# Dense/gather block split of passes 2 and 3, and the SBUF overlay that depends on it

A Trainium2 kernel in raw Bass, reviewed for correctness before it was run.

## The reference

~~~python
import numpy as np
import jax
import jax.numpy as jnp
def _softmax(x, axis=-1):
    return jax.nn.softmax(x, axis=axis)
def _gelu(x):
    return jax.nn.gelu(x, approximate=True)
def _silu(x):
    return jax.nn.silu(x)
def _sigmoid(x):
    return jax.nn.sigmoid(x)
def _layernorm(x, axis=-1, eps=1e-05):
    m = jnp.mean(x, axis=axis, keepdims=True)
    v = jnp.var(x, axis=axis, keepdims=True)
    return (x - m) / jnp.sqrt(v + eps)
def _scatter_add(tgt, idx, src, axis=0):
    return tgt.at[idx].add(src)
def _segment_sum(src, seg, n):
    return jax.ops.segment_sum(src, seg, n)
kernel_name = 'mk_gnn_resnorm_d4_gnn_r16_0c8bf1'
def setup_inputs(seed: int=0):
    np.random.seed(seed)
    _w = jnp.asarray
    def _rec_inputs():
        import jax
        import jax.numpy as jnp
        _gk = jax.random.key(seed)
        x = -0.0003713 + 1 * jax.random.normal(jax.random.fold_in(_gk, 1), (6250, 256), jnp.float32)
        _s = jax.random.randint(jax.random.fold_in(_gk, 2), (50000,), 0, 6250, jnp.int32)
        _d = jax.random.randint(jax.random.fold_in(_gk, 3), (50000,), 0, 6250, jnp.int32)
        _loop = jnp.arange(6250, dtype=jnp.int32)
        src = jnp.concatenate([_s, _d, _loop])
        dst = jnp.concatenate([_d, _s, _loop])
        _o = jnp.argsort(dst, stable=True)
        src = src[_o]
        dst = dst[_o]
        edge_weight = jax.random.uniform(jax.random.fold_in(_gk, 12), (106250,), jnp.float32, 0.0, 0.999999)
        return (x, src, dst, edge_weight)
    x, src, dst, edge_weight = _rec_inputs()
    def _L0_gnn_setup():
        import jax, jax.numpy as jnp
        import numpy as np
        N, IN_CH, HEADS, OUT_CH, E = (3125, 256, 4, 64, 50000)
        key = jax.random.key(seed)
        k1, k2, k3, k4, k5 = jax.random.split(key, 5)
        x = jax.random.normal(k1, (N, IN_CH), dtype=jnp.float32)
        edge_index = jax.random.randint(k2, (2, E), 0, N, dtype=jnp.int64)
        bw = float(np.sqrt(6.0 / (IN_CH + HEADS * OUT_CH)))
        ba = float(np.sqrt(6.0 / (HEADS + OUT_CH)))
        weight = jax.random.uniform(k3, (IN_CH, HEADS * OUT_CH), jnp.float32, -bw, bw)
        attn_l = jax.random.uniform(k4, (HEADS, OUT_CH), jnp.float32, -ba, ba)
        attn_r = jax.random.uniform(k5, (HEADS, OUT_CH), jnp.float32, -ba, ba)
        return {'x': x, 'edge_index': edge_index, 'weight': weight, 'attn_l': attn_l, 'attn_r': attn_r}
    _L0_gnn_all = _L0_gnn_setup()
    _L0_gnn_in = {k: v for k, v in _L0_gnn_all.items() if k in ('weight', 'attn_l', 'attn_r')}
    del _L0_gnn_all
    def _L1_gnn_setup():
        import jax, jax.numpy as jnp
        import numpy as np
        N_NODES = 3125
        key = jax.random.key(seed)
        k1, k2, k3 = jax.random.split(key, 3)
        x = jax.random.normal(k1, (N_NODES, 256), dtype=jnp.float32)
        W = jax.random.normal(k2, (256, 256), dtype=jnp.float32) * (1.0 / np.sqrt(256))
        edge_index = jax.random.randint(k3, (2, 100000), 0, N_NODES, dtype=jnp.int64)
        return {'x': x, 'W': W, 'edge_index': edge_index}
    _L1_gnn_all = _L1_gnn_setup()
    _L1_gnn_in = {k: v for k, v in _L1_gnn_all.items() if k in ('W',)}
    del _L1_gnn_all
    def _L2_gnn_setup():
        import jax, jax.numpy as jnp
        import numpy as np
        N_NODES = 3125
        N_EDGES = 100000
        D = 256
        def gcn_layer(x, row, col, w, W, b, n):
            x = x @ W
            deg = jax.ops.segment_sum(w, col, num_segments=n)
            dinv = jnp.where(deg > 0, jax.lax.rsqrt(deg), jnp.zeros((), x.dtype))
            norm = dinv[row] * w * dinv[col]
            out = jax.ops.segment_sum(norm[:, None] * x[row], col, num_segments=n)
            return out + b
        key = jax.random.key(seed)
        ks = jax.random.split(key, 6)
        X = jax.random.normal(ks[0], (N_NODES, D), dtype=jnp.float32)
        edge_index = jax.random.randint(ks[1], (2, N_EDGES), 0, N_NODES, dtype=jnp.int64)
        edge_weight = jax.random.uniform(ks[2], (N_EDGES,), dtype=jnp.float32)
        scale = 1.0 / np.sqrt(D)
        W1 = jax.random.normal(ks[3], (D, D), dtype=jnp.float32) * scale
        b1 = jnp.zeros((D,), dtype=jnp.float32)
        W2 = jax.random.normal(ks[4], (D, D), dtype=jnp.float32) * scale
        b2 = jnp.zeros((D,), dtype=jnp.float32)
        return {'X': X, 'edge_index': edge_index, 'edge_weight': edge_weight, 'W1': W1, 'b1': b1, 'W2': W2, 'b2': b2}
    _L2_gnn_all = _L2_gnn_setup()
    _L2_gnn_in = {k: v for k, v in _L2_gnn_all.items() if k in ('W1', 'b1', 'W2', 'b2')}
    del _L2_gnn_all
    def _L3_gnn_setup():
        import jax, jax.numpy as jnp
        import numpy as np
        key = jax.random.key(seed)
        k1, k2, k3 = jax.random.split(key, 3)
        N, E, D_IN, D_OUT = (6250, 200000, 256, 256)
        x = jax.random.normal(k1, (N, D_IN), dtype=jnp.float32)
        W = jax.random.normal(k2, (D_OUT, D_IN), dtype=jnp.float32) * (1.0 / np.sqrt(D_IN))
        edge_index = jax.random.randint(k3, (2, E), 0, N, dtype=jnp.int32)
        return {'x': x, 'W': W, 'edge_index': edge_index}
    _L3_gnn_all = _L3_gnn_setup()
    _L3_gnn_in = {k: v for k, v in _L3_gnn_all.items() if k in ('W',)}
    del _L3_gnn_all
    return {'x': x, 'src': src, 'dst': dst, 'edge_weight': edge_weight, 'L0_gnn_weight': _L0_gnn_in['weight'], 'L0_gnn_attn_l': _L0_gnn_in['attn_l'], 'L0_gnn_attn_r': _L0_gnn_in['attn_r'], 'L1_gnn_W': _L1_gnn_in['W'], 'L2_gnn_W1': _L2_gnn_in['W1'], 'L2_gnn_b1': _L2_gnn_in['b1'], 'L2_gnn_W2': _L2_gnn_in['W2'], 'L2_gnn_b2': _L2_gnn_in['b2'], 'L3_gnn_W': _L3_gnn_in['W']}
def reference(x, src, dst, edge_weight, L0_gnn_weight, L0_gnn_attn_l, L0_gnn_attn_r, L1_gnn_W, L2_gnn_W1, L2_gnn_b1, L2_gnn_W2, L2_gnn_b2, L3_gnn_W):
    import jax
    import jax.numpy as jnp
    def _L0_gnn_ref(x, edge_index, weight, attn_l, attn_r):
        import jax, jax.numpy as jnp
        import numpy as np
        N, IN_CH, HEADS, OUT_CH, E = (3125, 256, 4, 64, 50000)
        heads, out_ch = attn_l.shape
        n = x.shape[0]
        xt = jnp.matmul(x, weight).reshape(-1, heads, out_ch)
        row, col = (edge_index[0], edge_index[1])
        alpha_l = jnp.einsum('ehd,hd->eh', xt[row], attn_l)
        alpha_r = jnp.einsum('ehd,hd->eh', xt[col], attn_r)
        alpha = jax.nn.softmax(jax.nn.leaky_relu(alpha_l + alpha_r, 0.01), axis=1)
        tmp = jnp.einsum('nh,nhd->nd', alpha[:n], xt[col[:n]])
        out = jnp.broadcast_to(tmp[:, None, :], (n, heads, out_ch))
        return out.reshape(n, heads * out_ch)
    def _L1_gnn_ref(x, W, edge_index):
        import jax, jax.numpy as jnp
        import numpy as np
        N_NODES = 3125
        N = x.shape[0]
        src, dst = (edge_index[0], edge_index[1])
        h = x @ W
        deg = jax.ops.segment_sum(jnp.ones_like(dst, dtype=h.dtype), dst, num_segments=N)
        deg_inv_sqrt = jnp.where(deg > 0, jax.lax.rsqrt(jnp.maximum(deg, 1)), 0.0)
        norm = deg_inv_sqrt[src] * deg_inv_sqrt[dst]
        msgs = h[src] * norm[:, None]
        out = jax.ops.segment_sum(msgs, dst, num_segments=N)
        return out
    def _L2_gnn_ref(X, edge_index, edge_weight, W1, b1, W2, b2):
        import jax, jax.numpy as jnp
        import numpy as np
        N_NODES = 3125
        N_EDGES = 100000
        D = 256
        def gcn_layer(x, row, col, w, W, b, n):
            x = x @ W
            deg = jax.ops.segment_sum(w, col, num_segments=n)
            dinv = jnp.where(deg > 0, jax.lax.rsqrt(deg), jnp.zeros((), x.dtype))
            norm = dinv[row] * w * dinv[col]
            out = jax.ops.segment_sum(norm[:, None] * x[row], col, num_segments=n)
            return out + b
        n = X.shape[0]
        loop = jnp.arange(n, dtype=edge_index.dtype)
        row = jnp.concatenate([edge_index[0], loop])
        col = jnp.concatenate([edge_index[1], loop])
        w = jnp.concatenate([edge_weight, jnp.ones((n,), X.dtype)])
        h = jax.nn.relu(gcn_layer(X, row, col, w, W1, b1, n))
        h = jax.nn.relu(gcn_layer(h, row, col, w, W2, b2, n))
        return h
    def _L3_gnn_ref(x, W, edge_index):
        import jax, jax.numpy as jnp
        import numpy as np
        N = x.shape[0]
        loops = jnp.arange(N, dtype=edge_index.dtype)
        src = jnp.concatenate([edge_index[0], loops])
        dst = jnp.concatenate([edge_index[1], loops])
        deg = jax.ops.segment_sum(jnp.ones_like(src, dtype=x.dtype), src, num_segments=N)
        deg_rsqrt = jax.lax.rsqrt(deg)
        vals = deg_rsqrt[src] * deg_rsqrt[dst]
        h = x @ W.T
        msgs = vals[:, None] * h[dst]
        out = jax.ops.segment_sum(msgs, src, num_segments=N)
        return out
    edge_index = jnp.stack([src, dst])
    x = _layernorm(x + _L0_gnn_ref(x, edge_index, L0_gnn_weight, L0_gnn_attn_l, L0_gnn_attn_r), axis=-1)
    x = _layernorm(x + _L1_gnn_ref(x, L1_gnn_W, edge_index), axis=-1)
    x = _layernorm(x + _L2_gnn_ref(x, edge_index, edge_weight, L2_gnn_W1, L2_gnn_b1, L2_gnn_W2, L2_gnn_b2), axis=-1)
    x = _layernorm(x + _L3_gnn_ref(x, L3_gnn_W, edge_index), axis=-1)
    return x
_drawn_inputs = setup_inputs
def setup_inputs(seed=0):
    import zlib
    import numpy as np
    out = dict(_drawn_inputs(seed))
    spreads = {'L2_gnn_b1': (0.0, 0.1), 'L2_gnn_b2': (0.0, 0.1)}
    factors = {}
    for name, (base, spread) in spreads.items():
        noise = np.random.default_rng([zlib.crc32(name.encode()), seed]).standard_normal(out[name].shape)
        drawn = base * np.exp(spread * noise) if base else spread * noise
        out[name] = jnp.asarray(drawn.astype(out[name].dtype))
    for name, factor in factors.items():
        out[name] = (out[name] * factor).astype(out[name].dtype)
    return out
~~~

## The kernel before

This version passed the check below.

Parts that the change does not touch are left out, as marked.

~~~python
from contextlib import ExitStack
import concourse.bass as bass
from concourse import mybir
F32 = mybir.dt.float32
F32R = mybir.dt.float32r
BF16 = mybir.dt.bfloat16
I32 = mybir.dt.int32
U32 = mybir.dt.uint32
ALU = mybir.AluOpType
ACT = mybir.ActivationFunctionType
AX = mybir.AxisListType
N, D, E = 6250, 256, 106250
P = 128
NBK = 49
LAST = N - (NBK - 1) * P
EC = 831
ETAIL = E - (P - 1) * EC
NC = 18
HC = NC // 2
SPAN = NC * P
NK = NBK * NC
NPR = 25
NPOS = NPR + 1
ND = {2: 22, 3: 22}
NB0 = {p: NBK - n for p, n in ND.items()}
DN0 = {2: 0, 3: ND[2] * 7, 4: (ND[2] + ND[3]) * 7}
NDW = max(ND.values())
NBW = NBK - NDW
D1 = [1, 5, 9, 13, 17, 21]
GB1 = [b for b in range(NBK) if b not in D1]
G1 = {b: n for n, b in enumerate(GB1)}
PW = {b: i for i, b in enumerate([*range(NBW, NBK), *D1])}
NC1 = 13
PERM, FIRST_PAIR, LAST_PAIR = 9, 6, 6
NM1, HOT_AHEAD = 7, 4
CB, NB = 2, 4
NBT = (NPOS + CB - 1) // CB
AHEAD, LEAD, SLACK = {2: 6, 3: 26}, {2: 42, 3: 49}, {2: 10, 3: 24}
TAIL = 2
EPS = 1e-5
NG, NM, NX = 7, 4, 4
GB = 13
GROUPS = [0, 7, 14, 21, 28, 35, 42, 46, 49]
NGRP = len(GROUPS) - 1
GROUP_OF = [sum(b >= g for g in GROUPS[1:]) for b in range(NBK)]
DB = 7
NDEG = (EC + 7) // 8
ROW_AT, WINDOW_AT, TURN_AT = 3, 8, (11, 12, 13)
DIGIT_AT = (20, 21, 22, 23, 24, 25, 26)
DEGREE_AT, ROOT_AT = 31, 32
EARLY_AT = ((7, 14, 18), (20, 32, 34), (33, 39, 44), (34, 44, None), (39, None, None))
AMONG = {28 + 10 * x // 7: x for x in range(14)}
NRAW, SCALE_AT = 5, 38
NSG, PB_ = 13, 7
M0, NMP = 18, 6
MERGED = range(M0, M0 + NMP)
MB0, MB1 = 2 * M0, 2 * (M0 + NMP)
KEPT = [m_ for m_ in range(NSG) if 2 * m_ not in MERGED]
NKEPT = len(KEPT)
NCOL, NOWN = 25, 4
TAIL4 = 8
NG4, NM4, NR4 = 7, 3, 3
SELF = NCOL + NOWN
CAST_PARTS = [(0, 3), (3, 5), (5, 7)]
KEYS_AT = 11
NAW, NR = 4, 3
RINGS, HOTS = {2: 5, 3: 7}, {2: 8, 3: 10}
ROWS_BEFORE, HOTS_BEFORE, SUMS_LATER = {2: 3, 3: 4}, {1: HOT_AHEAD, 2: 2, 3: 3}, {2: 3, 3: 4}
CLOSE_BY = 24
FILL_C = 1
SG = 3
TW = 4
TG = [range(c, min(c + TW, NC)) for c in range(0, NC, TW)]
HEAD = (0, 1, 2, 5, 6, 3, 4)
HEAD_BLOCKS = [PB_ * i + j for i in HEAD for j in range(PB_)]
HEAD_PARTS = [range(0, 4), range(4, PB_)]
NHEAD = 2 * len(HEAD)
class Lane:
    def __init__(self, e):
        self.e, self.past = e, {}
    def wait_ge(self, sem, value):
        if value > self.past.get(sem, 0):
            self.past[sem] = value
            self.e.wait_ge(sem, value)
def rows_of(b):
    return LAST if b == NBK - 1 else P
def group(g):
    return slice(GROUPS[g], GROUPS[g + 1])
def by_due(steps):
    return sorted(steps, key=lambda x: x[0])
def follow_first(groups, blocks_before):
    V_, S_, T_ = [], [], []
    pos = 0
    def put(*step):
        nonlocal pos
        V_.append((pos, step))
        pos += 1
        return pos - 1
    ready = [(0, b) for b in range(blocks_before)]
    groups = list(groups)
    def open_(g):
        for i in range(3):
            k = put("soft", g, i)
        S_.append((k + 1, ("exp", g)))
    open_(groups[0])
    for n, g in enumerate(groups):
        blocks = list(range(GROUPS[g], GROUPS[g + 1]))
        for i in range(3, 6):
            put("soft", g, i)
        stages = ("mul", "mix", "sum", "stat", "aggr")
        for s in range(len(blocks) + len(stages) - 1):
            for j in reversed(range(len(stages))):
                if 0 <= s - j < len(blocks):
                    put(stages[j], blocks[s - j])
        k = put("norm", g, 0)
        S_.append((k + 1, ("root", g)))
        if n + 1 < len(groups):
            open_(groups[n + 1])
        for i in range(1, 6):
            k = put("norm", g, i)
        for i, b in enumerate(blocks):
            S_.append((k + 1 + i, ("normalize", b)))
            if blocks_before > 0:
                ready.append((k + 2 + i, b))
    k = 0
    for at_, b in ready:
        k = max(at_, k)
        T_.extend([(k, ("turn", b)), (k + 5, ("multiply", b))])
        S_.extend([(k + 1, ("turned", b)), (k + 6, ("table", b))])
        k += 4
    return by_due(V_), by_due(S_), by_due(T_)
EARLY = len(EARLY_AT)
LATE = range(GROUPS[EARLY], NBK)
BEHIND = [g for g, at_ in enumerate(EARLY_AT) if at_[2] is None]
SHARED = list(range(GROUPS[BEHIND[0]], NBK))[1::2]
def follow_late():
    V_, S_, T_ = [], [], []
    pos = 0
    def put(*step):
        nonlocal pos
        V_.append((pos, step))
        pos += 1
        return pos - 1
    for i in range(3):
        k = put("soft", EARLY, i)
    S_.append((4, ("exp", EARLY)))
    for n, g in enumerate(BEHIND):
        if EARLY_AT[g][1] is None:
            S_.append((8, ("root", g)))
        S_ += [(9 + 18 * n + 3 * i, ("normalize", b)) for i, b in enumerate(range(GROUPS[g], GROUPS[g + 1])) if b not in SHARED]
    for i in range(3, 6):
        put("soft", EARLY, i)
    ready = [(0, b) for b in range(len(AMONG), LATE[0])]
    stages = ("mul", "mix", "sum", "stat", "aggr")
    waiting = []
    def norm(g):
        for i in range(1, 6):
            k = put("norm", g, i)
        for i, b in enumerate(range(GROUPS[g], GROUPS[g + 1])):
            if b not in SHARED:
                S_.append((k + 1 + i, ("normalize", b)))
            ready.append((k + 3 + i, b))
    for s in range(len(LATE) + len(stages) - 1):
        for j in reversed(range(len(stages))):
            if 0 <= s - j < len(LATE):
                b = LATE[s - j]
                put(stages[j], b)
                if stages[j] == "aggr" and b + 1 in GROUPS:
                    k = put("norm", GROUP_OF[b], 0)
                    S_.append((k + 1, ("root", GROUP_OF[b])))
                    waiting.append((s + 2, GROUP_OF[b]))
        while waiting and waiting[0][0] <= s:
            norm(waiting.pop(0)[1])
    put("tops", 0)
    for _, g in waiting:
        norm(g)
    k = 0
    for at_, b in ready:
        k = max(at_, k)
        T_.extend([(k, ("turn", b)), (k + 4, ("multiply", b))])
        S_.extend([(k + 1, ("turned", b)), (k + 5, ("table", b))])
        k += 3
    S_ += [(k + 3, ("build", "dup", 0)), (k + 6, ("build", "totals", 0)), (k + 9, ("build", "cells", 0))]
    T_ += [(k + 5, ("build", "totals", 0)), (k + 6, ("build", "rank", 0)), (k + 7, ("build", "rank2", 0))]
    T_ += [(k + 8, ("build", "permute", 0, c)) for c in range(NC)]
    return by_due(V_), by_due(S_), by_due(T_)
BUILD0 = [("tops", 1), ("cellhot", 0), ("pieces",), ("pick", 0), ("pick2", 0), ("pack", 0), ("full", 0), ("over", 0), ("less", 0), ("slots", 0), ("load", 0),
          *(("place", 0, c) for c in range(0, NC, SG))]
FIRST = [follow_first([g], 0) for g in range(EARLY)] + [follow_late()]
def first_early():
    out = [[] for _ in range(NBK)]
    for g, (e, r, n) in enumerate(EARLY_AT):
        if r is not None:
            out[r].append(("root", g))
        out[e].append(("exp", g))
        if n is not None:
            for i, b in enumerate(range(GROUPS[g], GROUPS[g + 1])):
                out[min(n + i, NBK - 1)].append(("normalize", b))
    for b in range(NRAW):
        out[SCALE_AT + b].append(("scale", b))
    return out
FIRST_EARLY = first_early()
# ... lines 203 to 222 left out
def dense_of(p, k):
    return min(ND[p] * NBK, LEAD[p] + k * (ND[p] * NBK - LEAD[p]) // (chunks_of(p) - SLACK[p]))
def early_units(p, k):
    return min(AHEAD[3], TAIL * max(0, k + 1 - (chunks_of(2) - SLACK[2]))) if p == 2 else 0
# ... lines 227 to 230 left out
BORDER = build_order()
# ... lines 232 to 235 left out
PACE = pace()
# ... lines 237 to 240 left out
COLUMNS = columns()
COLUMNS_AT = {ks[-1] - NG + 1: i for i, ks in enumerate(COLUMNS) if i > 1}
# ... lines 243 to 256 left out
ORDER = {0: list(range(NBK)), **{p: [b for _, b in complete(p)] for p in (1, 2, 3)}}
PLACE = {p: {b: i for i, b in enumerate(order)} for p, order in ORDER.items()}
def follow_pass(p):
    V_, S_, T_ = [], [], []
# ... lines 261 to 301 left out
FOLLOW = [None] + [follow_pass(p) for p in (1, 2, 3)]
# ... lines 303 to 319 left out
BATCHES = [(i, batch) for i, b in enumerate(BORDER) for batch in batches_of(b)]
BATCH = {(BATCHES[n_][0], j): (n_, q) for n_ in range(len(BATCHES)) for q, j in enumerate(BATCHES[n_][1])}
PAIRED = [(i, j) for i, b in enumerate(BORDER) for j in positions_of(b) if pair_at(b, j) not in MERGED]
# ... lines 323 to 331 left out
PAIR_COUNT = numbered((i, j) for i, j in PAIRED if ends_bank(BORDER[i], j) or (plain(BORDER[i]) and ends_batch(i, j)))
COUNT_COUNT, WEIGH_COUNT = (numbered((i, j) for i, b in enumerate(BORDER) if dense(b) for j in range(NPOS) if ends_bank(b, j) or ends_batch(i, j))
# ... lines 334 to 352 left out
def build_steps():
    V_, S_, T_ = [], [], []
# ... lines 355 to 397 left out
BUILD = build_steps()
def head_steps():
    V_, S_, T_ = [], [], []
    end = chunks_of(3)
    k0 = min(k for k in range(end) if dense_of(3, k) >= ND[3] * NBK) + 2
    there = {b: d + 1 for d, (kind, b) in FOLLOW[3][1] if kind == "table"}
    k = 0
# ... lines 405 to 411 left out
HEAD_STEPS = head_steps()
# ... lines 413 to 443 left out
def general(nc, ctx, a, out, XS, TAB, settled):
    sb = lambda n, s, d=F32: ctx.enter_context(nc.sbuf_tensor(n, s, d))
    GX, GA = sb("GX", [P, NBK, D]), sb("GA", [P, NBK, D])
# ... lines 447 to 463 left out
    GP = [ctx.enter_context(nc.psum_tensor(f"GP{i}", [P, 512], F32)) for i in range(8)]
    s_gv, s_gp, s_ga, s_gi, s_gd, s_gz, s_gq, s_gs, s_go = (
        ctx.enter_context(nc.semaphore(f"s_g_{n}")) for n in ("v", "p", "a", "i", "d", "z", "q", "s", "o"))
    s_gg = {q: ctx.enter_context(nc.semaphore(f"s_g_g{q}")) for q in (1, 2, 3, 4)}
# ... lines 468 to 590 left out
    def tensor(e):
# ... lines 592 to 618 left out
        for q in (1, 2, 3, 4):
            for b in range(NBK):
# ... lines 621 to 627 left out
                e.wait_ge(s_gv, at["xT", q, b])
                W_ = gWt if q == 4 else gW[q - 1]
                e.matmul(GP[6][:, 0:D], gxT[:, 0, :], W_[:, 0, :], start=True, stop=False)
                e.matmul(GP[6][:, 0:D], gxT[:, 1, :], W_[:, 1, :], start=False, stop=True).then_inc(s_gp, 1)
            sums(("sum", q), gG, D)
    def gpsimd(e):
        e.wait_ge(s_gv, at["begin"])
        e.iota(giota[:, :], [[1, GB * P]], base=0, channel_multiplier=0, allow_small_or_imprecise_dtypes=True).then_inc(s_gi, 1)
        e.iota(gpid[:, :], [[1, 1]], base=0, channel_multiplier=1, allow_small_or_imprecise_dtypes=True).then_inc(s_gi, 1)
        e.memset(gone[:, :], 1.0).then_inc(s_gq, 1)
        for q in (1, 2, 3, 4):
            e.wait_ge(s_gs, 16 * NBK * q)
            e.wait_ge(s_gz, 16 * 4)
            for g in range(len(groups)):
                base = at[("sum", q), g]
                with e.Fori(0, EC) as i:
                    e.wait_ge(s_gv, i * 4 + (base + 3))
                    e.wait_ge(s_gq, i + (gg0[q] + g * EC + 1))
                    e.tensor_tensor(gseen[:, :], gone[:, :], gone[:, :], ALU.mult).then_inc(s_gq, 1)
                    e.indirect_dma_start(gG[:, :], None, TAB[q],
                                         bass.IndirectOffsetOnAxis(ap=gic[:, 0:1], axis=0)).then_inc(s_gg[q], 16)
    def sync(e):
        def dma(dst, src, s_):
            e.dma_start(dst, src).then_inc(s_, 16)
        e.wait_ge(s_gv, at["begin"])
        for t_, n_ in ((gki[0], "dst"), (gki[1], "src"), (gw, "edge_weight")):
            dma(t_[0:112, :], a[n_][0:112 * EC].rearrange("(p c) -> p c", c=EC), s_gd)
            dma(t_[112:127, :], a[n_][112 * EC:127 * EC].rearrange("(p c) -> p c", c=EC), s_gd)
            dma(t_[127:128, 0:ETAIL], a[n_][127 * EC:E].rearrange("(p c) -> p c", p=1), s_gd)
        dma(GX[:, :, :].rearrange("p b d -> p (b d)"), XS, s_gd)
        for t_, n_ in zip(gW, ("L1_gnn_W", "L2_gnn_W1", "L2_gnn_W2", "L3_gnn_W")):
            dma(t_[:, :, :], a[n_].rearrange("(t p) d -> p t d", p=P), s_gd)
        for t_, n_ in zip(gb, ("L2_gnn_b1", "L2_gnn_b2")):
            dma(t_[:, :], a[n_].rearrange("(o d) -> o d", o=1).to_broadcast([P, D]), s_gd)
        for q in (1, 2, 3, 4):
            dma(TAB[q][0:1, :], gz[0:1, 0:D], s_gz)
        for q in (1, 2, 3, 4):
            for b in range(NBK):
                e.wait_ge(s_gv, at["tab", q, b])
                dma(TAB[q][1 + b * P:1 + b * P + rows_of(b), :], GA[0:rows_of(b), b, :], s_gs)
        for b in range(NBK):
            e.wait_ge(s_gv, at["norm", 4, b])
            dma(out[b * P:b * P + rows_of(b), :], GX[0:rows_of(b), b, :], s_go)
        e.wait_ge(s_go, NBK * 16)
    return vector, scalar, tensor, gpsimd, sync
def program(nc, a, out):
    dr = lambda n, s, d=F32: nc.dram_tensor(n, s, d, kind="Internal").ap()
    TAB = [None] + [dr(f"T{i}", (N + 1, D)) for i in range(1, 5)]
    XS = dr("XS", (P, NBK * D))
    AT = dr("AT", (NSG, P, NBK * 512), BF16)
    AT0 = dr("AT0", (P, NBK * 512))
    AW = dr("AW", (NDW, P, 2 * NPR * P))
    with ExitStack() as ctx:
        flag = ctx.enter_context(nc.sbuf_tensor("flag", [1, 1], I32))
        named = {}
        def sem(n):
            if n not in named:
                named[n] = ctx.enter_context(nc.semaphore(n))
            return named[n]
        def tiles(stack):
            return lambda n, s, d=F32: stack.enter_context(nc.sbuf_tensor(n, s, d))
        whole = ExitStack()
        sb = tiles(whole)
        X = sb("X", [P, NBK, D])
        st, mv = sb("st", [P, NBK, 6]), sb("mv", [P, NBK, 2])
        q2 = sb("q2", [P, NBK, 2])
        rq = [sb(f"rq{i}", [P, NBK, 2]) for i in range(5)]
        nmr, dk = sb("nmr", [P, NBK]), sb("dk", [P, NBK])
        d1, d2, d3 = (sb(f"d{i}", [P, NBK]) for i in range(3))
        rstd = rq[4]
        bank = [whole.enter_context(nc.psum_tensor(f"PS{i}", [P, 512], F32)) for i in range(8)]
        PA, PT, PH, PR, PC = bank[0:2], bank[2], bank[3], bank[4], bank[5]
        PB = [bank[6], bank[7]]
        half = lambda t_, i: t_[:, (i % 2) * D:(i % 2 + 1) * D]
        bank1 = lambda b: PT if b in D1 else PA[G1[b] % 2]
        turns = lambda i: (PT, PA[1])[i % 2] if i < 3 * NBK else bank1(ORDER[1][i - 3 * NBK]) if i < 4 * NBK else PT
        projected = lambda p, b: (PH, PA[0])[b % 2] if p == 1 else bank1(b) if p == 2 else PH
        last = ExitStack()
        sb = tiles(last)
        HH = sb("HH", [P, 2, NBK, D], F32R)
        cr = [sb(f"cr{i}", [P, PB_, 512], F32R) for i in range(2)]
        br = [sb(f"br{i}", [P, PB_, 512], BF16) for i in range(3)]
        last.close()
        passes = ExitStack()
        sb = tiles(passes)
        H = sb("H", [P, NBK, D])
        rows4 = ExitStack()
        sb = tiles(rows4)
        H4 = sb("H4", [P, NBK, D])
        aw = [sb(f"aw{i}", [P, 7, P]) for i in range(NAW)]
        rows4.close()
        early = ExitStack()
        sb = tiles(early)
        win = sb("win", [P, 3, HC * P], I32)
        fst, rowi = sb("fst", [P, 2], I32), sb("rowi", [P, 1], U32)
        fstf, row98, o98, part, thr = (sb(n_, [P, 1]) for n_ in ("fstf", "row98", "o98", "part", "thr"))
        irep16 = sb("irep16", [P, 16, 6], BF16)
        dhb = [sb(f"dhb{i}", [P, 3 * DB, 16, 6], BF16) for i in range(2)]
        dha = [sb(f"dha{i}", [P, 3 * DB, 8, 6], BF16) for i in range(2)]
        adig, bdig = sb("adig", [P, NBK, NC], BF16), sb("bdig", [P, NBK, NC], BF16)
        ti = sb("ti", [P, NBK, NC], I32)
        pick8 = sb("pick8", [P, 8, P])
        mask6 = sb("mask6", [P, 8, 6])
        m6 = sb("m6", [P, DB, 48])
        dsum = sb("dsum", [P, NBK, 8])
        W1 = sb("Wt0", [P, 2, D])
        al, alb = sb("al", [P, NBK, 4]), sb("alb", [P, NBK, 4])
        amx, asum = sb("amx", [P, NBK]), sb("asum", [P, NBK])
        srcN, dstN = sb("srcN", [P, NBK], U32), sb("dstN", [P, NBK], U32)
        cnt = sb("cnt", [P, 2 * NBK])
        off98, pi = sb("off98", [P, 1]), [sb(f"pi{i}", [P, 1], I32) for i in range(3)]
        st98, sti = sb("st98", [P, 1]), sb("sti", [P, 1], U32)
        degI, dkI = sb("degI", [P, NBK]), sb("dkI", [P, NBK])
        keyi = sb("keyi", [P, EC], I32)
        early.close()
        late = ExitStack()
        sb = tiles(late)
        first_rows_ = sb("first_rows_", [P, KEYS_AT, D])
        keyS = sb("keyS", [P, EC], I32)
        tS = [sb(f"tS{i}", [P, EC], I32) for i in range(2)]
        merging = sb("merging", [P, 1572])
        late.close()
        sb = tiles(passes)
        celltab = sb("celltab", [P, NPR, NPOS], BF16)
        iob, irepD = sb("iob", [P, D], BF16), sb("irepD", [P, P, CB], BF16)
        OH = [sb(f"OH{i}", [P, NC, NPOS], BF16) for i in range(2)]
        OT = [sb(f"OT{i}", [P, NC, NMP], BF16) for i in range(2)]
        OHP = sb("OHP", [P, NC, 5, NPOS], BF16)
        sel, slot0 = sb("sel", [P, NC, NPOS + NMP]), sb("slot0", [P, NC])
        celld = [sb(f"celld{i}", [P, NC, 2], BF16) for i in range(2)]
        topd = [sb(f"topd{i}", [P, NC, 2], BF16) for i in range(2)]
        payd = [sb(f"payd{i}", [P, NC, 5, 2], BF16) for i in range(2)]
        S = sb("S", [P, HC, P], BF16)
        soh = [sb(f"soh{i}", [P, CB, D], BF16) for i in range(NB)]
        doh = [sb(f"doh{i}", [P, P, CB], BF16) for i in range(NB)]
        atp = [sb(f"atp{i}", [P, 512], BF16) for i in range(4)]
        wdoh = [sb(f"wdoh{i}", [P, 3, P, CB], BF16) for i in range(NB)]
        awp = [sb(f"awp{i}", [P, 512]) for i in range(3)]
        atf = [sb(f"atf{i}", [P, 512]) for i in range(2)]
        cf = [sb(f"cf{i}", [P, 512]) for i in range(2)]
        cellsG = sb("cellsG", [P, 2, NMP, NBK + 1], BF16)
        ownG = sb("ownG", [P, 2, 2 * NMP, 2], BF16)
        pay2 = sb("pay2", [P, NBK, 2, NC], BF16)
        slots, most = sb("slots", [P, NC]), sb("most", [P, NC])
        slot2 = sb("slot2", [P, NC, 2], BF16)
        top, topA = sb("top", [P, NBK, NC], BF16), sb("topA", [P, NBK, NC], BF16)
        clb = [sb(f"clb{i}", [P, 5, NPOS], BF16) for i in range(2)]
        clf = [sb(f"clf{i}", [P, NPOS, 2], BF16) for i in range(2)]
        clw = [sb(f"clw{i}", [P, NPOS]) for i in range(2)]
        payw = sb("payw", [P, len(PW), 3, NC], BF16)
        cell = sb("cell", [P, NBK, NC], BF16)
        lowerb, onesb, identb = (sb(n_, [P, P], BF16) for n_ in ("lowerb", "onesb", "identb"))
        prefix = sb("prefix", [P, NC * NPOS], BF16)
        prefixT = sb("prefixT", [P, NC * NMP], BF16)
        celltop, owntop = sb("celltop", [P, NMP], BF16), sb("owntop", [P, 2 * NMP], BF16)
        counted = [sb(f"counted{i}", [P, len(TG) + 1], BF16) for i in range(2)]
        fill2 = sb("fill2", [P, FILL_C])
        M_more = [sb(f"M{i}", [P, P]) for i in range(NM, NM1)]
        behind_pieces = sb("behind_pieces", [P, 136])
        second = ExitStack()
        W2 = tiles(second)("Wt1", [P, 2, D])
        second.close()
        R3 = sb("R3", [P, 2 * D], F32R)
        Gs = sb("Gs", [P, NG, D + 1])
        G = [Gs[:, i, :] for i in range(NG)]
        onehots = ExitStack()
        M = [tiles(onehots)(f"M{i}", [P, P]) for i in range(NM)] + M_more
        onehots.close()
        Mr = [sb(f"Mr{i}", [P, P], F32R) for i in range(NM)]
        def hots_behind(name, dtype):
            edges = ExitStack()
            t_ = tiles(edges)(name, [P, NBK, NC], dtype)
            edges.close()
            sb(f"{name}_kept", [P, NBW, NC], dtype)
            Mr.extend([sb(f"Mr{len(Mr) + i}", [P, P], F32R) for i in range(3)])
            sb(f"{name}_rest", [P, 16])
            return t_
        idx = hots_behind("idx", U32)
        dlo = sb("dlo", [P, NBK, NC])
        wD = hots_behind("wD", F32)
        iot, ident, ones = sb("iot", [P, P]), sb("ident", [P, P]), sb("ones", [P, P])
        pid = sb("pid", [P, 1])
        base128 = sb("base128", [P, NBK])
        W0 = sb("W0", [P, 2, 264])
        W3 = sb("Wt2", [P, 2, D])
        staged = ExitStack()
        tst = tiles(staged)("tst", [P, 2, D])
        staged.close()
        R4 = sb("R4", [P, 2 * D], F32R)
        W4, W4r = W0, tst
        b1 = sb("bc0", [P, D])
        unused = lambda t_: t_[:, NBW:NBK, :].rearrange("p b c -> p (b c)")
        b2 = unused(dlo)[:, 0:D]
        hb = [sb(f"hb{i}", [P, D]) for i in range(3)]
        atl, atr, wtmp = hb
        xT = [sb(f"xT{i}", [P, 2, P]) for i in range(NX // 2)]
        R = [sb(f"R{i}", [P, 2 * D], F32R) for i in range(NR - 1)]
        turned2 = ExitStack()
        xT += [tiles(turned2)(f"xT{i}", [P, 2, P]) for i in range(NX // 2, NX)]
        turned2.close()
        R.append(sb(f"R{NR - 1}", [P, 2 * D], F32R))
        R += [R3, R4]
        fourth = ExitStack()
        sb = tiles(fourth)
        key4, idx4 = sb("key4", [P, NMP, 2, SELF + 1]), sb("idx4", [P, NMP, 2, NCOL + NOWN], U32)
        degrees_ = ExitStack()
        sb = tiles(degrees_)
        hi, lof = sb("hi", [P, EC], BF16), sb("lof", [P, EC], BF16)
        irep2 = sb("irep2", [P, P, 2], BF16)
        big = [sb(f"big{i}", [P, 8 * (P + NBK)], BF16) for i in range(2)]
        degrees_.close()
        third = ExitStack()
        R += [tiles(third)(f"R{i}", [P, 2 * D], F32R) for i in range(len(R), RINGS[3])]
        third.close()
        sb = tiles(fourth)
        G4 = sb("G4", [P, NG4, D])
        Mr4 = [sb(f"Mr4{i}", [P, P], F32R) for i in range(NM4)]
        iot4 = sb("iot4", [P, P])
        fourth.close()
        sb = tiles(passes)
        counts1 = sb("counts1", [P, NBK * P], BF16)
        wrest = counts1[:, :].bitcast(F32)[:, 0:len(PW) * NC].rearrange("p (b c) -> p b c", c=NC)
        xT0 = xT + [counts1[:, (8 + i) * 2 * D:(9 + i) * 2 * D].bitcast(F32).rearrange("p (t n) -> p t n", t=2) for i in range(NX0 - NX)]
        edges4, bad4 = sb("edges4", [P, 1]), sb("bad4", [P, 3])
        tot, bad, ok = sb("tot", [P, 1]), sb("bad", [P, 1]), sb("ok", [P, 3])
        rt = [sb(f"rt{i}", [P, NBK]) for i in range(4)]
        rs = rt
        degS = sb("degS", [P, NBK])
        nodes = win[:, 2, 0:2 * P].rearrange("p (i n) -> p i n", i=2)
        apart = ti[:, 0:NPOS, :].rearrange("p b c -> p (b c)")
        apartT = ti[:, NPOS:NPOS + NMP, :].rearrange("p b c -> p (b c)")
        turnsT = dhb[0][:, :, :, :].rearrange("p g t i -> p (g t i)").bitcast(I32)[:, NPOS * NC:(NPOS + NMP) * NC]
        TC, TR = NC * NMP, NPOS * NC + len(TG)
        turns_ = dhb[0][:, :, :, :].rearrange("p g t i -> p (g t i)").bitcast(I32)[:, 0:NPOS * NC]
        junk = win[:, 0, 0:EC].bitcast(BF16)[:, 0:EC]
        heads = lambda t_: t_.rearrange("p (h d) -> p h d", h=4)
        KD, KS = (win[0:2 * NBK, i, :] for i in range(2))
        KW = win[0:2 * NBK, 2, :].bitcast(F32)
        s_v = sem("s_v")
        at = {}
        s_io, s_tr, s_xt, s_pj, s_ev = sem("s_io"), sem("s_tr"), sem("s_xt"), sem("s_pj"), sem("s_ev")
        s_mm, s_nt, s_st, s_wn, s_tot = sem("s_mm"), sem("s_nt"), sem("s_st"), sem("s_wn"), sem("s_tot")
        s_rw, s_ng, s_tw = sem("s_rw"), sem("s_ng"), sem("s_tw")
        s_dg, s_ds, s_sqd, s_ex, s_sq, s_nm, s_hid = (sem(n_) for n_ in ("s_dg", "s_ds", "s_sqd", "s_ex", "s_sq", "s_nm", "s_hid"))
        s_rk, s_pm, s_ce, s_pc, s_ar = sem("s_rk"), sem("s_pm"), sem("s_ce"), sem("s_pc"), sem("s_ar")
        s_tc, s_te, s_ct, s_du = (sem(n_) for n_ in ("s_tc", "s_te", "s_ct", "s_du"))
        s_cc, s_kc, s_cf, s_u1 = (sem(n_) for n_ in ("s_cc", "s_kc", "s_cf", "s_u1"))
        s_wg, s_kw, s_wc, s_dn, s_lo, s_hi = (sem(n_) for n_ in ("s_wg", "s_kw", "s_wc", "s_dn", "s_lo", "s_hi"))
        s_ap, s_wp = [sem(f"s_ap{i}") for i in range(4)], [sem(f"s_wp{i}") for i in range(3)]
        s_af = [sem(f"s_af{i}") for i in range(2)]
        s_el, s_e4 = [sem(f"s_el{i}") for i in range(4)], sem("s_e4")
        s_la = [sem(f"s_la{i}") for i in range(NAW)]
        s_t2 = [sem(f"s_t2{i}") for i in range(2)]
        s_t3, s_h3 = [sem(f"s_t3{i}") for i in range(2)], [sem(f"s_h3{i}") for i in range(8)]
        s_dgs, s_sq3, s_bad, s_w4, s_wt = sem("s_dgs"), sem("s_sq3"), sem("s_bad"), sem("s_w4"), sem("s_wt")
        s_cv, s_ca, s_p4, s_ld = sem("s_cv"), sem("s_ca"), sem("s_p4"), [sem(f"s_ld{i}") for i in range(3)]
        s_rk2, s_rw4, s_m4 = sem("s_rk2"), sem("s_rw4"), sem("s_m4")
        s_t4 = [sem(f"s_t4{i}") for i in range(4)]
        s_g4 = [sem(f"s_g4{i}") for i in range(NG4)]
        s_tb1, s_sc = sem("s_tb1"), sem("s_sc")
        s_g = [sem(f"s_g{i}") for i in range(NG)]
        s_xs, s_out = sem("s_xs"), sem("s_out")
        L = {n: sem(f"l_{n}") for n in ("w0", "dst0", "dst1", "row", "atl", "atr", "sN", "sNt", "dN", "dNt", "src", "win",
                                        "W1", "W2", "W3", "W4", "b1", "b2")}
        l_x = [sem(f"l_x{i}") for i in range(9)]
        def gather_of(n):
            return n % NG, 16 * (n // NG + 1)
        MOFF = {1: 0, 2: chunks_of(1), 3: chunks_of(1) + chunks_of(2), 4: chunks_of(1) + chunks_of(2) + chunks_of(3)}
        def ring(sizes):
            used_by, out = {}, {}
            for p in (2, 3):
                for k in range(chunks_of(p)):
                    m, i = MOFF[p] + k, k % sizes[p]
                    out[m] = i, used_by.get(i, MOFF[2] - 1) + 1
                    used_by[i] = m
            return out
        ROWS_AT, HOTS_AT = ring(RINGS), ring(HOTS)
        block_of = lambda p, k: GB1[k // NC] if p == 1 else k // NC
        def pass_gather(p, k):
            return 2 * NBK + MOFF[p] + k
        def turn_at(p, i):
            return 2 * NBK + (p - 1) * NBK + i
        def turn_of(p, b):
            return TURN0["table", b] if p == 1 else turn_at(p, PLACE[p - 1][b])
        def project_at(p, i):
            return NBK + (p - 1) * NBK + i
        def project_of(p, b):
            return PRODUCT0["table", b] if p == 1 else project_at(p, PLACE[p - 1][b])
        def project_with(n):
            if n >= len(TURNS0):
                return n - NBK
            kind, i = TURNS0[n]
            return PRODUCT0["rows", i // 2] if kind == "edge" else PRODUCT0["table", i]
        def places(n):
            return NX0 if n < len(TURNS0) else NX if n < turn_at(3, 0) else NX // 2
        def xT_of(n):
            return (xT0 if n < len(TURNS0) else xT)[n % places(n)]
        def slot_free(w, n):
            m = n - NG - 2 * NBK
            if m < 0:
                w.wait_ge(s_tr, TURN0["edge", n - NG] + 1)
            elif m < MOFF[2]:
                w.wait_ge(s_mm, m + 1)
            else:
                w.wait_ge(s_v, at["low", m])
        def weighed_before(i):
            return sum(b >= NBW for b in BORDER[:i])
        def counted_before(i):
            return sum(b in D1 for b in BORDER[:i])
        def fills():
            return [(kind, i, m_) for i, b in enumerate(BORDER) for m_ in range(NSG)
                    for kind in (("keep", "keepw") if b >= NBW else ("keep", "keepc") if b in D1 else ("keep",))
                    if kind != "keep" or m_ in KEPT]
        FILLS = fills()
        FILL = {x: i for i, x in enumerate(FILLS)}
        RING = [PB[0], PB[1], PH]
        def fill_bank(*which):
            return RING[FILL[which] % 3]
        def kept(kind, i, m_):
            if kind == "keepc":
                return s_kc, counted_before(i) * NSG + m_ + 1
            return (s_ar, i * NKEPT + KEPT.index(m_) + 1) if kind == "keep" else (s_kw, weighed_before(i) * NSG + m_ + 1)
        def fill_free(w, *which):
            i = FILL[which] - 3
            if i >= 0:
                w.wait_ge(*kept(*FILLS[i]))
        def read_through(w):
            w.wait_ge(s_pm, NC // SG * NBK)
            w.wait_ge(s_ce, NBK)
            w.wait_ge(s_pc, len(PAIR_COUNT))
            w.wait_ge(s_wg, len(WEIGH_COUNT))
            w.wait_ge(s_tw, NBT * NDW)
            w.wait_ge(s_cc, len(COUNT_COUNT))
            w.wait_ge(s_v, at["bad"])
            for i in range(3):
                w.wait_ge(s_wp[i], 16 * len(range(i, NSG, 3)))
        def built(w):
            for i in range(4):
                w.wait_ge(s_ap[i], 16 * len(range(i, NBK * (NKEPT - 1), 4)))
            for i in range(2):
                w.wait_ge(s_af[i], 16 * len(range(i, NBK, 2)))
            for i in range(3):
                w.wait_ge(s_wp[i], 16 * len(range(i, NDW * NSG, 3)))
            w.wait_ge(s_pc, len(PAIR_COUNT))
            w.wait_ge(s_wg, len(WEIGH_COUNT))
            w.wait_ge(s_cc, len(COUNT_COUNT))
            w.wait_ge(s_cf, NC1 * len(D1))
            w.wait_ge(s_u1, NC1 * len(D1))
            w.wait_ge(s_v, at["bad"])
        def high_pairs(B, g, g2):
            return B[:, 8 * P:8 * P + g * NBK].rearrange("p (q j g) -> p q j g", j=NBK, g=g2)
# ... lines 979 to 1000 left out
        PIECES = [(g, i) for g in KEPT[1:] for i in range(PB_)]
        wide = lambda g: 512 if g < NSG - 1 else P
        blocks_of = lambda g: range(4 * g, min(4 * g + 4, NBK))
        SIX = [PR, PC, PB[0], PB[1], PA[0], PA[1]]
# ... lines 1005 to 1023 left out
        def vector(e):
# ... lines 1025 to 1134 left out
            def soft(g, i):
                s7 = group(g) if g < EARLY else slice(LATE[0], NBK)
                n7 = s7.stop - s7.start
                A_, B_ = al[:, s7, :], alb[:, s7, :]
# ... lines 1139 to 1485 left out
            def behind_(step):
# ... lines 1487 to 1515 left out
                elif kind == "cellhot":
                    O_ = OH[j]
# ... lines 1518 to 1540 left out
                elif kind == "full":
                    after(("pick", i))
                    for g0, g1, t0 in merged_columns(own):
                        O_ = OH[j][:, :, t0:t0 + g1 - g0]
# ... lines 1545 to 2012 left out
        def tensor(e):
# ... lines 2014 to 2072 left out
            WT = {1: W1, 2: W2, 3: W3, 4: W4}
            WS = {1: "W1", 2: "W2", 3: "W3"}
# ... lines 2075 to 2112 left out
            def behind_(step):
# ... lines 2114 to 2126 left out
                if kind == "totals":
                    O_ = OH[i % 2]
# ... lines 2129 to 2138 left out
                elif kind == "rank":
                    O_ = OH[i % 2]
# ... lines 2141 to 2228 left out
            def unit(p, u):
# ... lines 2230 to 2233 left out
                if s_ == 0:
                    if d >= 2:
                        w.wait_ge(s_v, at["bias", b - 2] if p == 3 else at["sum", 2, b - 2])
                    elif p == 3:
                        w.wait_ge(s_v, at["sum", 2, NBK - 2 + (d - ND[2]) % 2])
                    else:
                        w.wait_ge(s_ar, NBK * NKEPT)
# ... lines 2241 to 2426 left out
        def sync(e):
# ... lines 2428 to 2483 left out
            def loads(p):
                free = lambda u: min(k for k in range(chunks_of(p) + 1) if dense_of(p, k) >= u)
                return [(free(max(0, 7 * (n_ - NAW + 1))), (load, p, n_)) for n_ in range(ND[p] * 7)]
            def stores(p):
                return [(d + 1 + (ROWS_BEFORE[p] if p > 1 else 0), (store, p + 1, s_[1])) for d, s_ in FOLLOW[p][1] if s_[0] == "table"]
# ... lines 2489 to 2578 left out
def kernel(**inputs):
# ... lines 2580 to 2584 left out
    for name, v in inputs.items():
        v = np.ascontiguousarray(v)
        arrays[f"in_{name}"] = v
        args[name] = nc.dram_tensor(f"in_{name}", v.shape, mybir.dt.from_np(v.dtype), kind="ExternalInput").ap()
    out = nc.dram_tensor("out_0", (N, D), F32, kind="ExternalOutput").ap()
# ... lines 2590 to 2593 left out
~~~

## The change

The kernel handles some destination blocks of the two weighted GCN passes with dense adjacency products and the rest with gathered rows and one-hot matmuls. This version raises the dense share from 22 to 24 of 49 blocks in both passes. That removes 36 gather chunks per pass in exchange for 98 dense units, bringing the two streams closer to the same pace. The filler behind `idx` and `wD` grows because the kept part of those tables is now two blocks shorter.

~~~diff
--- before.py
+++ after.py
@@ -20,9 +20,9 @@
 SPAN = NC * P
 NK = NBK * NC
 NPR = 25
 NPOS = NPR + 1
-ND = {2: 22, 3: 22}
+ND = {2: 24, 3: 24}
 NB0 = {p: NBK - n for p, n in ND.items()}
 DN0 = {2: 0, 3: ND[2] * 7, 4: (ND[2] + ND[3]) * 7}
 NDW = max(ND.values())
 NBW = NBK - NDW
@@ -799,9 +799,9 @@
             t_ = tiles(edges)(name, [P, NBK, NC], dtype)
             edges.close()
             sb(f"{name}_kept", [P, NBW, NC], dtype)
             Mr.extend([sb(f"Mr{len(Mr) + i}", [P, P], F32R) for i in range(3)])
-            sb(f"{name}_rest", [P, 16])
+            sb(f"{name}_rest", [P, 48])
             return t_
         idx = hots_behind("idx", U32)
         dlo = sb("dlo", [P, NBK, NC])
         wD = hots_behind("wD", F32)
~~~

## The check

The check is the build for the chip, then a run in the instruction-level simulator with its race detector on. The run must end, and the outputs must be finite and agree with the reference within bounds. The ways it can end:

A. it passes
B. a data race: two accesses to the same memory (SBUF, PSUM or DRAM) that nothing orders, a PSUM bank conflict among them
C. a semaphore race: a wait that different increments can meet, or an increment or clear that is not ordered with a wait and can change what the wait sees
D. deadlock or hang: instructions wait on each other for ever, whether the build finds the cycle, the simulator stops, or the run times out
E. NaN or inf turns up in an output or on the way
F. wrong values: finite, but they differ from the reference by more than the check allows
G. a read of memory that was never written or still holds another tile's data, or an access out of bounds
H. the build refuses the kernel: no space, an operand or instruction that the hardware rules do not allow, or a check of the builder such as low-precision accumulation
I. the chip stops the program with an error

## The review, before the run

**Derived sizes.** `NB0` and `NBW` go from 27 to 25, and `NDW` to 24. If a pass gathers 18 chunks per non-dense block, it has 450 chunks instead of 486. Dense units go from 1078 to 1176 and `aw` loads from 154 to 168. `D1` tops out at 21, so it stays disjoint from the dense range and `PW` has 30 distinct entries.

**Tables behind the one-hot ring.** `idx` and `wD` take 49·18·4 = 3528 bytes. Their replacement is kept 25·18·4 = 1800, three `Mr` of 512, and `rest` of 192, which is exactly 3528. With tiles rounded to 32 bytes, both old and new layouts come to 3552. `dlo`, `wD` and `iot` therefore do not collide with the overlay. The extra `Mr` tiles cover only blocks 25 and up, which passes 2 and 3 do not gather. `ring` starts every slot at `MOFF[2] - 1`, so the last pass-1 chunk is done first.

**`b2` in `dlo`.** The unused part is 24·18 = 432 words, and 256 are needed. Safe.

**`payw` grows, and later tiles move.** This is the riskiest layout effect. `payw` goes from 3024 to 3240 bytes, so everything after it moves about 224 bytes. Offsets below are relative to the end of `H`.
- `early` ends near 49600 and `late` near 27536. Both lie below `payw` at about 55808, so neither meets a moved tile.
- `H4` plus `aw` end at 64512. `M_more` previously ended at about 64288 and now ends at about 64512. All of it still lies under `aw[3]`, and `behind_pieces` still separates `R3` from `aw`.
- `lowerb` now also touches `aw[3]`. It is a constant of the build, and `read_through` waits for the build's matmul counts.
- `cr[1]` and `br[0..2]` meet the same tiles as before. `R[0]` moves from about 100928 to 101152, still above the end of `br[2]` at 100352.
- `wrest` is 2160 bytes. It stays below `hi` (2848 bytes into that region) and below the `xT0` slices, which start at bf16 column 4096 of `counts1`.

**SBUF capacity.** The stack totals roughly 226.7 KB, against the 224 KiB per partition (229376 bytes) that the Trainium skill's SBUF page gives. The old version already used about 226.5 KB, beyond the usual 208 KiB after DMA scratch, so the scratch must be set smaller in code not shown. The growth is only about 224 bytes.

**Semaphore counts.** `read_through` and `built` use `NBT * NDW`, `NDW * NSG` and lengths of generated lists. `fill_free` derives from `FILLS`. `DN0` becomes 0, 168, 336. No literal 22 or 27 remains in the visible code that stands for the old split.

**Bank parity.** 22 and 24 are both even, and 27 and 25 are both odd. `(d - ND[2]) % 2` and choices by block parity are unchanged. No accumulation group should move into a bank half whose neighbour is still open, which matters because a starting matmul clears the written bits of the whole bank (the Trainium skill's PSUM page).

**Schedule and deadlock.** `dense_of(3, 426)` = 49 + 1127 = 1176, so the `min` in `head_steps` exists and the head starts the same distance from the end. `dense_of(2, 440)` = 42 + 1134 = 1176. `free` asks for at most 7·164 = 1148 units.

A dense block now completes about every 18.5 to 19 chunks, against about 22 before, while a gathered block takes 18. Blocks reach the follow steps about every 9.2 chunks instead of 9.9. Block `b` waits for the sum of `b - 2`, which still leaves more than a dozen chunks. Refilling an `aw` slot leaves about 8 chunks, which is tighter but still ordered by waits.

**Numerics.** `aw` is fp32 and the two extra blocks use the path that already served 22. The AW writes are sized by `NDW`.

**Least trust.** The hidden `build_order`, `pace` and `follow_pass` must place two more weighed blocks without putting a consumer ahead of its producer. The SBUF limit comes second.

Chances: A 75%, B 6%, C 2%, D 7%, E 1%, F 2%, G 2%, H 5%, I 0%.
Forecast: A.

## The result

The version failed with a data race.

~~~text
RaceCondition: Single-core race (core 0)
WRITE(H4) without proper synchronization with prior op WRITE(merging) which is DVE instruction #4518, but this WRITE is only synchronized with DVE instructions through #4503.
Prior Instruction I-7545 : DVE TensorScalarPtr out=[dt.float32@merging_set+1500:[[1572, 128], [1, 24]]] in=[dt.bfloat16@ownG_set+24:[[48, 128], [1, 24]], 0.5] op0=AluOpType.is_ge reverse0=False op1=AluOpType.bypass reverse1=False apply_transpose=False is_tensor_scalar_addr=False is_scalar_tensor_tensor=False is_tensor_tensor_scan=False negate_second_output=False  update:S[s_v]++1
Current Instruction I-25402 : ACT Activation wait:S[s_pj]>=150 out=[dt.float32@H4_set+6656:[[12544, 128], [1, 256]]] in=[dt.float32@PS3_set:[[512, 128], [1, 256]], 0, dt.float32@d1_set+26:[[49, 128], [1, 1]], 0] func=ActivationFunctionType.Copy  update:S[s_ev]++1
~~~

## The repair

A later version passed the same check. Against the failing version:

~~~diff
--- before.py
+++ after.py
@@ -29,19 +29,19 @@
 D1 = [1, 5, 9, 13, 17, 21]
 GB1 = [b for b in range(NBK) if b not in D1]
 G1 = {b: n for n, b in enumerate(GB1)}
 PW = {b: i for i, b in enumerate([*range(NBW, NBK), *D1])}
 NC1 = 13
 PERM, FIRST_PAIR, LAST_PAIR = 9, 6, 6
 NM1, HOT_AHEAD = 7, 4
 CB, NB = 2, 4
 NBT = (NPOS + CB - 1) // CB
-AHEAD, LEAD, SLACK = {2: 6, 3: 26}, {2: 42, 3: 49}, {2: 10, 3: 24}
+AHEAD, LEAD, SLACK = {2: 6, 3: 24}, {2: 42, 3: 49}, {2: 10, 3: 24}
 TAIL = 2
 EPS = 1e-5
 NG, NM, NX = 7, 4, 4
 GB = 13
 GROUPS = [0, 7, 14, 21, 28, 35, 42, 46, 49]
 NGRP = len(GROUPS) - 1
 GROUP_OF = [sum(b >= g for g in GROUPS[1:]) for b in range(NBK)]
 DB = 7
 NDEG = (EC + 7) // 8
@@ -56,19 +56,19 @@
 MERGED = range(M0, M0 + NMP)
 MB0, MB1 = 2 * M0, 2 * (M0 + NMP)
 KEPT = [m_ for m_ in range(NSG) if 2 * m_ not in MERGED]
 NKEPT = len(KEPT)
 NCOL, NOWN = 25, 4
 TAIL4 = 8
 NG4, NM4, NR4 = 7, 3, 3
 SELF = NCOL + NOWN
 CAST_PARTS = [(0, 3), (3, 5), (5, 7)]
-KEYS_AT = 11
+KEYS_AT = 9
 NAW, NR = 4, 3
 RINGS, HOTS = {2: 5, 3: 7}, {2: 8, 3: 10}
 ROWS_BEFORE, HOTS_BEFORE, SUMS_LATER = {2: 3, 3: 4}, {1: HOT_AHEAD, 2: 2, 3: 3}, {2: 3, 3: 4}
 CLOSE_BY = 24
 FILL_C = 1
 SG = 3
 TW = 4
 TG = [range(c, min(c + TW, NC)) for c in range(0, NC, TW)]
 HEAD = (0, 1, 2, 5, 6, 3, 4)
~~~

## Which parts matter

Each of these was run through the same check:

- only the part of the repair at lines 38 to 38 (from `AHEAD, LEAD, SLACK = {2: 6, 3: 26}, {2: 42, 3: 49}, {2: 10, 3: 24}`) of the failing version: failed with a data race, as before
- only the part of the repair at lines 65 to 65 (from `KEYS_AT = 11`) of the failing version: deadlocked ("DeadlockException: Deadlock detected! / simulate(): machine quiescent with 49 timeline(s) still parked — deadlock: /   core 0 I-10037: parked on SemWait { wait: SyncWait { sync_type: semaphore, id: 111, ant_name: Some("s_rw"), wait_mode: sem_ge_imm, wait_value: Some(451), wait_reg: None }, receive_overhead_ns: 7 }")

## Why

**The overlay.** `H4` and the `late` group share bytes. `rows4.close()` and `early.close()` come before `late` is opened, so both start at the end of `H`.

In `H4`, block b takes bytes 1024·b to 1024·b + 1023 of that region. In `late`, `first_rows_` takes 11·1024 = 11264 bytes, and `keyS` and the two `tS` take 3·3328 = 9984 with 32-byte rounding. `merging` then starts at 21248 and its 1572 words end at 27536. Without rounding the total for the keys and both `merging` offsets drop by 12 bytes, which does not change the argument below.

**What the change moved.** With `ND` at 22, `NB0` was 27, and block 27 of `H4` starts at 27648, 112 bytes past the end of `merging`. With `ND` at 24, `NB0` is 25. Blocks 25 (25600–26623) and 26 (26624–27647) become dense blocks, and both lie over `merging`. `KEYS_AT = 11` stayed as it was.

**The message.** `H4_set+6656` is 26·256, the start of block 26, and `d1_set+26` names the same block. That write covers `merging` from word 1344 to its last word, 1571. The DVE write at `merging_set+1500` is 24 words long and falls inside it. ACT had seen DVE only through #4503, and the write is #4518.

**Why block 26 comes so early.** If the wait is index plus one, `s_pj>=150` is product 149. By `project_at` that is p = 3 and place 2 in `ORDER[2]`. Taking 18 chunks per gathered block, so 450 in pass 2, `dense_of(2, k)` reaches 49 at k = 3 and 98 at k = 22, while block 0 ends at chunk 17. The order then starts 25, 0, 26. In the old split, block 26 was the last gathered block and would be written much later. The first dense blocks are written near the start of the pass, and by the message the write of block 26 is not ordered after this DVE use of the merge scratch.

**The repair.** `KEYS_AT = 9` shortens `first_rows_` by 2048 bytes. `merging` then ends at 25488, again 112 bytes below the first dense block, now at 25600. This is a cure: the dense rows and the scratch no longer share bytes. Gathered blocks 9 and 10 now lie under `keyS`, and the passing run shows no race there.

The partial runs agree that this line is needed against the race: the `AHEAD` line alone "failed with a data race, as before".

`KEYS_AT` alone does not pass. It ends in a deadlock with 49 parked timelines, of which one is printed: `s_rw`, wait value 451. If `s_rw` counts one row tile per chunk from pass 2, 451 is the first chunk of pass 3, just past the 450 of pass 2. `AHEAD[3]` from 26 to 24 removes the deadlock. The old value is 27 − 1 and the new one 25 − 1, so it too appears to follow `NB0[3]`, though no printed line says so. By the byte ranges above it has no part in removing the reported race.

**Not settled.**
- The printed lines do not show what should produce the 451st increment, so the holder cannot be placed in code order against the waiter.
- In `early_units`, `TAIL` times the ten slack chunks gives at most 20 for k below 450, so neither 26 nor 24 binds there. The use that matters is in lines left out, or at a larger k.
- It is open whether the deadlock already lay behind the race in the failing version or comes from `KEYS_AT = 9` meeting `AHEAD[3] = 26`.
- The waits that ordered gathered blocks against this scratch are not printed. Nor is it shown why the report names block 26 and not block 25.

The `rest` filler of 48 words has nothing to do with the fault: the repair leaves it alone and passes.

## On a chip

It could do harm on a chip: ACT and DVE run independently, and the overview page of the Trainium skill calls unsynchronised access to the same memory a real hazard. Depending on which write lands first, 24 words per partition of `H4` block 26 would hold comparison results, or merge flags would hold table values. Whether real timing brings the two together is not shown.

## The review in hindsight

The review had the decisive number and compared it with the wrong thing: "`early` ends near 49600 and `late` near 27536. Both lie below `payw` at about 55808, so neither meets a moved tile." It looked for an overlay broken by a moved tile, and did not ask whether one can break with every tile in place. Here no tile in that region moved. What moved was the set of `H4` blocks written early, because `NB0` fell from 27 to 25.

`H4` was checked only at its far end, against `aw` and `M_more`. One more product would have shown the new overlap. The old first dense block starts at 27·1024 = 27648, just above 27536, and the new one starts at 25·1024 = 25600, below it. A gap of 112 bytes in the old version was a sign that `KEYS_AT = 11` had been fitted to the old split.

"No literal 22 or 27 remains in the visible code" looked for the number itself and missed two constants that stand for it in another form: 11 rows of padding, which fit it through byte ranges, and `AHEAD[3] = 26`, which appears to follow `NB0[3]`.

The review placed the least trust in the hidden schedule and second in the SBUF limit, and gave B 6%. The overlap can be worked out from printed allocation lines, and the printed `dense_of` shows that the first dense blocks complete early. The waits around the merge scratch are not printed, so the code as shown gives a strong suspicion of a race and not a proof.

## What to carry to other kernels

When a split point moves, recompute which indices of an overlaid array are written early, and compare their byte ranges with the scratch beneath them, even if no tile has moved. A gap of a few bytes between scratch and the first early index suggests that a padding constant was fitted to the old split. Such constants can come in sets: here one of the two alone left the race and the other alone deadlocked, so a repair that clears the first message needs a full run.
